# A change to a kernel

A Trainium2 kernel in raw Bass. Each change is traced through the code before it is run; then its result is given, and at the end why.

## The inputs

The reference program's inputs, by name, type and shape:

~~~text
x: float32 [16, 64, 256]
ctx_2048: float32 [16, 64, 256]
pos_BxS2: int32 [16, 64]
itok_BxS_4096_4607: int32 [16, 64]
mask_1xSxS2_ff0: float32 [1, 64, 64]
g_xattn: float32 [4]
g_ffn: float32 [4]
L0_xattn_Wi: float32 [768, 16]
L0_xattn_bi: float32 [16]
L0_xattn_Wf: float32 [768, 16]
L0_xattn_bf: float32 [16]
L0_xattn_ln_scale: float32 [256]
L0_ffn_w_gate: float32 [1024, 256]
L0_ffn_w_up: float32 [1024, 256]
L0_ffn_w_down: float32 [256, 1024]
L1_xattn_Wq: float32 [64, 64]
L1_xattn_bq: float32 [64]
L1_xattn_Wk: float32 [64, 64]
L1_xattn_bk: float32 [64]
L1_xattn_Wv: float32 [64, 64]
L1_xattn_bv: float32 [64]
L1_xattn_Wo: float32 [64, 64]
L1_xattn_bo: float32 [64]
L1_ffn_router_w: float32 [256, 8]
L1_ffn_gate_w: float32 [8, 256, 512]
L1_ffn_up_w: float32 [8, 256, 512]
L1_ffn_down_w: float32 [8, 512, 256]
L2_xattn_Wq: float32 [256, 2048]
L2_xattn_bq: float32 [2048]
L2_xattn_Wk: float32 [256, 512]
L2_xattn_bk: float32 [512]
L2_xattn_Wv: float32 [256, 512]
L2_xattn_bv: float32 [512]
L2_xattn_Wo: float32 [2048, 256]
L2_xattn_qn_w: float32 [128]
L2_xattn_kn_w: float32 [128]
L2_ffn_gate_w: float32 [16, 256]
L2_ffn_expert_up_w: float32 [16, 352, 256]
L2_ffn_expert_down_w: float32 [16, 256, 176]
L2_ffn_shared_up_w: float32 [704, 256]
L2_ffn_shared_down_w: float32 [256, 352]
L3_xattn_Wq: float32 [2048, 256]
L3_xattn_Wk: float32 [512, 256]
L3_xattn_Wv: float32 [512, 256]
L3_xattn_Wo: float32 [256, 2048]
L3_xattn_q_norm_w: float32 [128]
L3_xattn_k_norm_w: float32 [128]
L3_ffn_w_gate_up: float32 [2048, 256]
L3_ffn_w_proj: float32 [256, 1024]
~~~

## The kernel

This version passes the check below. Parts that the changes do not touch are left out, as marked.

~~~python
from contextlib import ExitStack
import numpy as np
import concourse.bass as bass
from concourse import mybir
F32 = mybir.dt.float32
BF16 = mybir.dt.bfloat16
I32 = mybir.dt.int32
ALU = mybir.AluOpType
ACT = mybir.ActivationFunctionType
AX = mybir.AxisListType
P = 128
B, S, D = 16, 64, 256
N = B * S
NT = N // P
KC = D // P
# ... lines 16 to 22 left out
        self.sem, self.n = sem, 0
# ... lines 24 to 29 left out
        self.nc, self.at, self.end = nc, start, end
    def __call__(self, name, shape, dt):
        size = int(np.prod(shape[1:])) * (2 if dt == BF16 else 4)
        self.at = (self.at + 63) // 64 * 64
# ... lines 34 to 39 left out
        self.sem, self.start = sem, start
    def at(self, n):
        return self.sem, self.start + n
def bc(ap, axis, n):
    v = ap.unsqueeze(axis)
    shape = list(v.shape)
    shape[axis] = n
    return v.broadcast_to(shape)
def program(nc, a):
    ctx = ExitStack()
    with ctx:
        def sb(name, shape, dt=F32):
            return ctx.enter_context(nc.sbuf_tensor(name, shape, dt))
        def sem(name):
            return ctx.enter_context(nc.semaphore(name))
        xt = sb("x_tok", [P, NT, D])
# ... lines 56 to 65 left out
        gates = sb("gates", [P, 8])
# ... lines 67 to 75 left out
        ps = ctx.enter_context(nc.psum_tensor("psum", [P, 8, 512], F32))
        psb = ps[:, :, :].bitcast(BF16)
        dve_step, act_step, pool_step = Chain(sem("dve_step")), Chain(sem("act_step")), Chain(sem("pool_step"))
# ... lines 79 to 113 left out
        def ln_tiles(e, first, last):
            own = slice(first, last)
            for i in range(first, last):
                ins = e.bn_stats(st6[:, i, :], xt[:, i, :])
            dve_step(e, ins)
            for i in range(first, last):
                ins = e.bn_aggr(mv[:, i, :], st6[:, i, :])
            dve_step(e, ins)
            dve_step(e, e.tensor_scalar(ve[:, own], mv[:, own, 1], LN_EPS, None, ALU.add))
            rsqrt(e, dve_step, rstd[:, own], ve[:, own], [last - first])
            for i in range(first, last):
                e.tensor_scalar(yt[:, i, :], xt[:, i, :], mv[:, i, 0:1], rstd[:, i:i + 1],
                                ALU.subtract, ALU.mult).then_inc(y_ready, 1)
        def ln_dve(e):
            ln_tiles(e, 0, NT)
        def turn_pe(e, turn, src, ln=0):
# ... lines 130 to 167 left out
        def setup_sync(e):
# ... lines 169 to 173 left out
            e.dma_start(gates[:, 0:4], a["g_xattn"].unsqueeze(0).broadcast_to([P, 4])).then_inc(loaded, 16)
            e.dma_start(gates[:, 4:8], a["g_ffn"].unsqueeze(0).broadcast_to([P, 4])).then_inc(loaded, 16)
            e.dma_start(ct[:, :, :], a["ctx"].rearrange("(t p) d -> p t d", p=P)).then_inc(loaded, 16)
            e.dma_start(xt[:, :, :], a["x"].rearrange("(t p) d -> p t d", p=P)).then_inc(loaded, 16)
# ... lines 178 to 180 left out
        def setup_pe(e):
            e.wait_ge(loaded, LOADED)
            turn_pe(e, 0, ct)
            e.sem_inc(stage_done, 1)
            e.wait_ge(yT_ps, 4)
            e.wait_ge(stage_done, 4)
        def setup_act(e):
# ... lines 188 to 195 left out
            e.sem_inc(trig_f, 1)
# ... lines 197 to 200 left out
        def setup_dve(e):
# ... lines 202 to 212 left out
            e.sem_inc(trig_f, 1)
# ... lines 214 to 307 left out
        def l0_pe(e):
# ... lines 309 to 311 left out
            for bank, cols in ((4, slice(32, 64)), (5, slice(0, 32))):
                n = 0
                for kc in range(6):
                    src = (yTh, yTl) if kc < KC else (cTh, cTl)
# ... lines 316 to 379 left out
        def l0_act(e):
# ... lines 381 to 383 left out
            for n in range(4):
                cc, h2 = n // 2, n % 2
                e.activation(Qh[:, cc, h2, :], yTh[:, cc, :], ACT.Copy, scale=l0hm[:, h2:h2 + 1]).then_inc(l0_qb, 1)
# ... lines 387 to 389 left out
            e.activation(T_[:, :], T_[:, :], ACT.Ln, bias=1.0).then_inc(l0_l, 1)
            e.wait_ge(l0_m, 1)
            e.activation(fl[:, :, :, :].rearrange("p c g r -> p (c g r)"), ps[:, 4, 0:L0_T], ACT.Exp, scale=-1.0).then_inc(l0_e, 1)
            def f0_sum(n):
# ... lines 394 to 396 left out
                if n == 2:
                    e.wait_ge(f0_r, 3)
                    e.sem_inc(f0_su, 1)
            def f0_scaled(n):
                e.wait_ge(f0_sc, 1)
                e.activation(f0w[:, n, :], f0w[:, n, :], ACT.Identity, scale=f0c[:, 6 + n:7 + n], bias=f0c[:, 10:11]).then_inc(f0_r, 1)
            def f0_ternary(n):
                e.wait_ge(f0_r, 4 + n)
                e.activation(f0q[:, n, :], f0w[:, n, :], ACT.Sign, bias=f0c[:, 11:12]).then_inc(f0_q, 1)
# ... lines 406 to 427 left out
        def l0_dve(e):
# ... lines 429 to 437 left out
            e.sem_inc(l0_f, 1)
# ... lines 439 to 446 left out
            e.sem_inc(l0_md, 1)
# ... lines 448 to 454 left out
            def parts(g):
                own, t = slice(32 * g, 32 * g + 32), slice(g * L0_T, (g + 1) * L0_T)
# ... lines 457 to 463 left out
                e.sem_inc(l0_lh, 1)
# ... lines 465 to 470 left out
            def copied(i):
                e.wait_ge(l0_h, i + 1)
                if i == 3:
                    dve_step(e, e.tensor_scalar(f0c[:, 3:6], ps[:, 7, 500:503], 1.0 / (FF0 * D), 1e-5, ALU.mult, ALU.max))
                    dve_step(e, e.reciprocal(f0c[:, 6:9], f0c[:, 3:6]))
                    e.sem_inc(f0_sc, 1)
# ... lines 477 to 492 left out
            def variances(u):
# ... lines 494 to 499 left out
                e.sem_inc(l0_vr, 1)
            def residual(u):
                two = slice(2 * u, 2 * u + 2)
                rs, hv = l0rs[:, u, :], Hs[:, two, :, 0:DH0]
                full = [P, 2, NH0, DH0]
                if u < L0_U - 1:
                    e.wait_ge(l0_rs, u + 1)
                else:
                    rsqrt(e, dve_step, rs, l0v[:, u, :], [2 * NH0])
                dve_step(e, e.tensor_tensor(rs, rs, l0n[:, u, :], ALU.mult))
                dve_step(e, e.tensor_tensor(hv, hv, rs.rearrange(by_head, t=2).unsqueeze(3).broadcast_to(full), ALU.mult))
                dve_step(e, e.tensor_tensor(hv, hv, lnsc[:, :].rearrange("p (h d) -> p h d", h=NH0).unsqueeze(1).broadcast_to(full), ALU.mult))
                x = xt[:, two, :].rearrange("p t (h d) -> p t h d", h=NH0)
                dve_step(e, e.tensor_tensor(x, x, hv, ALU.add))
# ... lines 514 to 533 left out
        def l0_pool(e):
# ... lines 535 to 537 left out
            e.sem_inc(l0_va, 1)
# ... lines 539 to 660 left out
        def f0_act(e):
            e.activation(f0c[:, 15:16], f0c[:, 10:11], ACT.Silu)
            for cc in range(KC):
                e.wait_ge(f0_xp, cc + 1)
                e.activation(f0xT[:, cc, :], psb[:, cc, :], ACT.Copy).then_inc(f0_xT, 1)
            def silu(i):
# ... lines 667 to 671 left out
                e.activation(f0s[:, i % 2, :], ps[:, 0:2, :].rearrange("p a b -> p (a b)"), ACT.Silu, scale=f0k[:, 0, i:i + 1]).then_inc(f0_si, 1)
            def interT(i):
# ... lines 674 to 676 left out
                e.activation(f0T[:, i % 2, :, :].rearrange("p j t -> p (j t)"), ps[:, 6:8, :].rearrange("p a b -> p (a b)"), ACT.Copy).then_inc(f0_te, 1)
            def rounded(i):
# ... lines 679 to 681 left out
                e.activation(f0z32[:, i % 2, :], ps[:, 4:6, :].rearrange("p a b -> p (a b)"), ACT.Identity,
                             scale=f0m[:, 24 + i:25 + i], bias=f0c[:, 10:11]).then_inc(f0_rd, 1)
            def zT(i):
# ... lines 685 to 687 left out
                e.activation(f0zT[:, i % 2, :, :].rearrange("p j t -> p (j t)"), psb[:, 6, :], ACT.Copy).then_inc(f0_zt, 1)
# ... lines 689 to 699 left out
        def f0_dve(e):
# ... lines 701 to 708 left out
            e.sem_inc(f0_x, 1)
# ... lines 710 to 713 left out
            e.sem_inc(f0_x, 1)
# ... lines 715 to 719 left out
            e.sem_inc(f0_k, 1)
# ... lines 721 to 753 left out
            def residual(i):
                e.wait_ge(f0_o, i + 1)
                e.scalar_tensor_tensor(xt[:, i, :], ps[:, 0, 0:D], f0m[:, 16 + i:17 + i], xt[:, i, :], ALU.mult, ALU.add).then_inc(f0_ou, 1)
            for n in F0_STEPS:
# ... lines 758 to 763 left out
                if f0_tile(n, 2) is not None:
                    residual(n - 2)
                if f0_tile(n, -1) is not None:
                    butterflies(n + 1)
            e.wait_ge(f0_ou, NT)
            finish(e, 3)
        def f0_pool(e):
# ... lines 771 to 781 stand in the diff
        c1sel = m("c1_selectors", [P, 4, 4, P], BF16)
        c1one = m("c1_ones_rows", [P, P], BF16)
        c1on = m("c1_ones", [P, T1], BF16)
        c1R = m("c1_rope_terms", [P, 4, T1], F32)
        c1h = m("c1_qk_hi", [P, 2, 2, T1], BF16)
        c1l = m("c1_qk_lo", [P, 2, 2, T1], BF16)
        c1v = m("c1_values_1", [P, 2, 2, NH1, 32], F32)
        c1QK = m("c1_qk_stacked", [P, 3, 2, T1], BF16)
        c1Q4 = m("c1_q_and_max", [P, 2, T1], BF16)
# ... lines 791 to 798 stand in the diff
        c1_read = sem("c1_bank7_read")
        c1_sel = sem("c1_stacks_in_psum")
        c1_qk = sem("c1_stacks_ready")
        c1_sm = sem("c1_scores_in_psum")
        c1_mx = sem("c1_max_ready")
        c1_mc = sem("c1_max_columns_ready")
        c1_st = sem("c1_scoresT_in_psum")
        c1_p = sem("c1_probs_ready")
        c1_vr = sem("c1_values_ready")
# ... lines 808 to 820 stand in the diff
            i, r = n // NH1, n % NH1
# ... lines 822 to 829 stand in the diff
        def c1_group(n, lag):
            return (n - lag) // 4 if n >= lag and (n - lag) % 4 == 0 and n - lag < H1 else None
        def c1_steps():
            for n in range(C1_SLOTS):
                yield from c1_jobs(n)
                if c1_maxed(n) is not None:
                    yield "q4", c1_maxed(n)
        c1_order = list(c1_steps())
        for n, key in enumerate(c1_order):
            c1_events[key] = n + 1
        def c1_score_bank(n):
            return (0, 1, 5)[n % 3]
        def c1_sync(e):
# ... lines 843 to 849 stand in the diff
            e.dma_start(c1sel[:, :, :, :], a["c1_sel"]).then_inc(c1_in.sem, 16)
            e.dma_start(c1one[:, :], a["c1_one"]).then_inc(c1_in.sem, 16)
        C1_IN = 16 * 7
        def c1_bank7(e, what, idx):
            n = c1_events[what, idx] - 1
            if n:
                e.wait_ge(c1_read, n)
        def c1_pe(e):
            e.wait_ge(*c1_in.at(C1_IN))
            e.wait_ge(c1_z, 1)
            def project(what, i):
                c1_bank7(e, what, i)
                if what == "v":
                    for kt in range(2):
                        ins = e.matmul(ps[:, 7, kt * P:(kt + 1) * P], ct[:, i, kt * P:(kt + 1) * P], c1w[:, 4, :], start=True, stop=True)
                else:
                    w, src = (0, yt) if what == "q" else (2, ct)
                    if what == "q":
# ... lines 868 to 870 left out
                ins.then_inc(c1_full, 1)
            def stacks(u):
                i, g = u // 4, u % 4
                e.wait_ge(c1_hl, 2 * i + 2)
# ... lines 875 to 880 left out
                e.matmul(ps[:, 6, T1:2 * T1], c1one[:, :], c1on[:, :], start=False, stop=True).then_inc(c1_sel, 1)
            def queries_with_max(u):
# ... lines 883 to 891 left out
                ins.then_inc(c1_full, 1)
            def scores(n):
                u, r = n // 4, slice(32 * (n % 4), 32 * (n % 4) + 32)
                if n >= 3:
                    e.wait_ge(c1_mx, n - 2)
                for qt in range(2):
                    ins = e.matmul(ps[:, c1_score_bank(n), qt * T1:(qt + 1) * T1], c1QK[r, u % 3, 0, qt * P:(qt + 1) * P], c1QK[r, u % 3, 1, :],
                                   start=True, stop=True, tile_position=(32 * (n % 4), 0))
                ins.then_inc(c1_sm, 1)
            def scoresT(n):
                u, r = n // 4, slice(32 * (n % 4), 32 * (n % 4) + 32)
                if n % 4 == 0:
                    e.wait_ge(c1_read, c1_events["q4", u])
                if n >= 2:
                    e.wait_ge(c1_p, n - 1)
                for kt in range(2):
                    ins = e.matmul(ps[:, 2 + n % 2, kt * T1:(kt + 1) * T1], c1QK[r, u % 3, 1, kt * P:(kt + 1) * P], c1Q4[r, u % 2, :],
                                   start=True, stop=True, tile_position=(32 * (n % 4), 0))
                ins.then_inc(c1_st, 1)
            def values(u):
# ... lines 912 to 937 stand in the diff
                e.wait_ge(c1_dv, i + 1)
                e.matmul(ps[:, 7, 0:T1], c1w[:, 5, :], c1O[:, :], start=True, stop=True).then_inc(c1_full, 1)
            for n in range(C1_SLOTS):
                u, j = n // 4, n % 4
                for what, i in c1_jobs(n):
                    if what == "wo":
                        out_projected(i)
                    elif what == "num":
                        picked(i)
                    else:
                        project(what, i)
                if n == 0:
                    stacks(0)
                if n < H1:
                    if j == 0:
                        e.wait_ge(c1_qk, u + 1)
                    scores(n)
                if C1_EXP <= n < H1 + C1_EXP:
                    scoresT(n - C1_EXP)
                if c1_maxed(n) is not None:
# ... lines 958 to 965 stand in the diff
        def c1_act(e):
            def stacks(u):
                e.wait_ge(c1_sel, u + 1)
                if u >= 3:
                    e.wait_ge(c1_st, 4 * (u - 2))
                e.activation(c1QK[:, u % 3, :, :], ps[:, 6, :].rearrange("p (r t) -> p r t", r=2), ACT.Copy).then_inc(c1_qk, 1)
            def queries_with_max(u):
                e.wait_ge(c1_full, c1_events["q4", u])
                if u >= 2:
                    e.wait_ge(c1_st, 4 * (u - 1))
                e.activation(c1Q4[:, u % 2, :], ps[:, 7, 0:T1], ACT.Copy).then_inc(c1_read, 1)
            def exponentials(n):
                e.wait_ge(c1_st, n + 1)
                if n >= 8 and n % 4 == 0:
# ... lines 980 to 996 stand in the diff
                if C1_EXP <= n < H1 + C1_EXP:
# ... lines 998 to 1017 stand in the diff
            e.sem_inc(c1_z, 1)
            def project(what, i):
                e.wait_ge(c1_full, c1_events[what, i])
# ... lines 1021 to 1029 stand in the diff
                    return
                r = 0 if what == "q" else 1
                if i:
                    e.wait_ge(c1_hl, 2 * i + r - 1)
                for t in range(2):
# ... lines 1035 to 1055 stand in the diff
                xv = c1X[:, u % 2, :, :].rearrange("p q (j r) -> p q j r", r=32)
                if u >= 2:
                    e.wait_ge(c1_full, c1_events["q4", u - 2])
                dve_step(e, e.tensor_scalar(xv[:, :, :, 24], mv_, -1.0, None, ALU.mult))
                dve_step(e, e.scalar_tensor_tensor(xv[:, :, :, 25], mv_, -1.0, xv[:, :, :, 24], ALU.mult, ALU.subtract))
                e.sem_inc(c1_mc, 1)
# ... lines 1062 to 1072 stand in the diff
                    e.tensor_reduce(c1M[:, u % 2, j, :], ps[:, c1_score_bank(n), :].rearrange("p (q t) -> p q t", q=2), AX.X, ALU.max).then_inc(c1_mx, 1)
# ... lines 1074 to 1082 stand in the diff
                r = 0 if what == "q" else 1
                e.wait_ge(c1_read, c1_events[what, i])
                pool_step(e, e.tensor_tensor(c1R[:, 2 * r, :], c1R[:, 2 * r, :], c1R[:, 2 * r + 1, :], ALU.add))
                if i >= 2:
# ... lines 1087 to 1097 stand in the diff
        s_lx = sem("moe_exp_in")
        s_ex = sem("moe_exp_ready")
        s_cw = sem("moe_combine_ready")
        s_ct = sem("moe_combineT_in_psum")
        s_cr = sem("moe_combineT_ready")
        s_w = [sem(f"moe_w_loaded{i}") for i in range(5)]
        M2_SHARED = 3
        def moe(tag, k, ln, turn, experts, chunks, group, route, use, loads_before):
# ... lines 1106 to 1161 left out
            def split_hi(e, q, s, it):
# ... lines 1163 to 1165 left out
                e.activation(wh[:, s, :], wr[:, s, :], ACT.Copy).then_inc(s_wh, 1)
# ... lines 1167 to 1173 left out
            def pe(e):
# ... lines 1175 to 1189 left out
                def down(n, s, half, b, first):
                    e.wait_ge(s_hl, n + 1)
                    for j in range(4):
# ... lines 1193 to 1195 left out
                        for x, (l, r) in enumerate(((hh, wh), (hl, wh), (hh, wl))):
                            ins = e.matmul(o, l[:, b, t], r[:, s, 2 * D:3 * D], start=(first and i % 2 == 0 and x == 0), stop=False,
                                           skip_group_check=True)
                    ins.then_inc(s_d, 1)
                def body(it):
                    for n_ in range(steps):
                        s, half = n_ // 2, n_ % 2
# ... lines 1203 to 1233 left out
            def act(e):
                turn_act(e, turn, yTh, yTf)
                e.sem_inc(s_lx, 1)
# ... lines 1237 to 1240 left out
                def body(it):
                    for n_ in range(steps):
                        s, half = n_ // 2, n_ % 2
# ... lines 1244 to 1255 left out
                        e.activation(hh[:, n_ % hb, :], hf[:, n_ % hb, :], ACT.Copy).then_inc(s_hh, 1)
# ... lines 1257 to 1259 left out
            def dve(e):
# ... lines 1261 to 1264 left out
                def shared_h(n):
# ... lines 1266 to 1269 left out
                    e.scalar_tensor_tensor(hf[:, n % hb, :], ps[:, 5, :], gates[:, 6:7], sg[:, n % 2, :], ALU.mult, ALU.mult).then_inc(s_m1, 1)
                    e.wait_ge(s_m1, n + 1)
                    e.sem_inc(s_m2, 1)
                route(e, ps[:, 7, 0:NT * experts].rearrange("p (t n) -> p t n", t=NT), cw, rt, big, lvl, use, shared_h)
                e.sem_inc(s_cw, 1)
                e.wait_ge(s_ct, use + 1)
                src = ps[0:32, 6:8, :].rearrange("p a b -> p (a b)")
                for part in range(3):
                    dve_step(e, e.tensor_copy(c2_[:, :], src))
                    if part < 2:
                        dve_step(e, e.tensor_tensor(c1_[:, :], src, c2_[:, :], ALU.subtract))
                        src = c1_[:, :]
                    dve_step(e, e.tensor_copy(cwT[32 * part:32 * part + 32, :], c2_[:, :]))
                e.sem_inc(s_cr, 1)
# ... lines 1284 to 1301 left out
            def pool(e):
                for q in range(2):
                    split_lo(e, q, q, 0)
                def body(it):
                    for n_ in range(steps):
                        s, half = n_ // 2, n_ % 2
# ... lines 1308 to 1330 left out
        def route_grouped(e, lg, cw, rt, big, lvl, use, shared_h):
# ... lines 1332 to 1340 left out
            e.sem_inc(s_lx, 1)
# ... lines 1342 to 1399 left out
        FI = 1024
# ... lines 1401 to 1441 left out
        def f3_load(e, r):
            src = a["f3_proj"] if r == 2 else a["f3_gate_up"][r * FI:(r + 1) * FI, :]
            e.dma_start(f3w.rearrange("p (t c) -> p t c", c=FI if r == 2 else D), src.rearrange("(t p) c -> p t c", p=P)).then_inc(f3_in, 16)
# ... lines 1445 to 1467 left out
        def m1_pe(e, context_pe):
# ... lines 1469 to 1495 left out
            def gate_up(t):
                own = e.value_load(m1ei[0:1, t:t + 1], min_val=0, max_val=7 * W1)
# ... lines 1498 to 1537 left out
        def m1_act(e, context_act):
            for b in range(4):
                cc, th = b % 2, b // 2
                e.wait_ge(yT_ps, 8 + b + 1)
                e.activation(m1yT[:, cc, th * HALF:(th + 1) * HALF], ps[:, b, :], ACT.Copy).then_inc(yTh_ready, 1)
            def f3_part(n):
                r, part = n // 3, n % 3
                if part == 0:
# ... lines 1546 to 1548 left out
                    e.activation(f3b, f3w, ACT.Copy).then_inc(f3_b, 1)
# ... lines 1550 to 1556 left out
            e.activation(m1pr[:, :], m1mx[:, :], ACT.Exp, scale=-1.0).then_inc(m1_ex.sem, 1)
            for n in range(3):
                f3_part(n)
            def hT(t):
# ... lines 1561 to 1563 left out
                e.activation(m1hT[:, t % 2, :, :], ps[:, 5, :].rearrange("p (c t) -> p c t", c=4), ACT.Copy).then_inc(m1_ht.sem, 1)
# ... lines 1565 to 1579 left out
        def m1_dve(e):
            ln_tiles(e, NT - 1, NT)
            e.sem_inc(yTl_ready, 1)
# ... lines 1583 to 1590 left out
            e.sem_inc(m1_mx.sem, 1)
# ... lines 1592 to 1595 left out
            e.sem_inc(m1_one.sem, 1)
# ... lines 1597 to 1608 left out
            e.sem_inc(m1_slot.sem, 1)
# ... lines 1610 to 1613 left out
            e.sem_inc(m1_slot.sem, 1)
# ... lines 1615 to 1779 left out
        def a2_context_act(e):
            a2_tokens_copied(e, 0)
            for x in range(NT + A2_EARLY_V):
                i, r = x % NT, x // NT
                own = a2v[:, i, :, :].rearrange("p j d -> p (j d)") if r else a2kw[:, i, :]
                e.wait_ge(*a2_kp.at(x + 1))
                e.activation(own, ps[:, x % 4, :], ACT.Copy).then_inc(a2_cr, 1)
        def a2_pe(e):
# ... lines 1788 to 1842 left out
            def out_and_squares(n):
# ... lines 1844 to 1854 left out
                for k in range(4):
                    if g is not None:
# ... lines 1857 to 1859 left out
                        ins = e.matmul(ps[:, 7, at_:at_ + 1], a2qs[:, g % 4, s_:s_ + P], onesf[:, 0:1], start=(c == 0 and k == 0), stop=True,
                                       skip_group_check=True)
                        if k == 3:
                            ins.then_inc(a2_sp.sem, 1)
                    if u is not None:
                        h = 4 * c + k
                        ins = e.matmul(ps[:, 7, 0:D], a2at[:, i % 2, h, :, :], a2wo[:, h, :], start=(h == 0 and g is None), stop=(h == HQ - 1),
                                       skip_group_check=True)
# ... lines 1868 to 1890 left out
        def a2_act(e):
# ... lines 1892 to 1907 left out
            def exponentials(w):
                e.wait_ge(*a2_mx.at(w + 1))
                for c in range(8):
                    own = a2sc[:, w % 3, c * S:(c + 1) * S]
# ... lines 1912 to 1930 left out
        def a2_dve(e):
# ... lines 1932 to 1939 left out
            def queries(g):
# ... lines 1941 to 1945 left out
                bias = bc(a2c[:, 4 * j:4 * j + 4], 1, 2).unsqueeze(3).broadcast_to([P, 2, 4, S])
# ... lines 1947 to 1960 left out
            def outT(w):
                i, hb = w // 2, w % 2
                e.wait_ge(*a2_op.at(w + 1))
                if i >= 2:
                    e.wait_ge(*a2_wp.at(i - 1))
                for b2 in range(2):
                    for j in range(2):
                        h = 8 * hb + 4 * j
                        ins = e.tensor_scalar(a2at[:, i % 2, h:h + 4, b2, :],
                                              ps[:, 1 + 2 * b2, j * 256:(j + 1) * 256].rearrange("p (h t) -> p h t", h=4),
                                              a2c[:, 20 + 2 * hb + j:21 + 2 * hb + j], None, ALU.add)
                ins.then_inc(a2_o.sem, 1)
# ... lines 1973 to 1997 left out
            def residual(i):
                e.wait_ge(*a2_wp.at(i + 1))
                e.scalar_tensor_tensor(xt[:, i, :], ps[:, 7, 0:D], gates[:, 2:3], xt[:, i, :], ALU.mult, ALU.add).then_inc(a2_res.sem, 1)
# ... lines 2001 to 2026 left out
        def a2_pool(e):
            pool_step(e, e.memset(a2half[:, :], -0.5))
            for n in A2_SLOTS:
# ... lines 2030 to 2041 left out
                if a2_unit(n, 1) is not None:
# ... lines 2043 to 2045 left out
                    e.tensor_tensor(v, v, bc(a2sm[:, w % 3, :], 2, S), ALU.mult).then_inc(a2_p.sem, 1)
# ... lines 2047 to 2116 left out
        def a3_pe(e):
# ... lines 2118 to 2178 left out
            def out_and_squares(n):
# ... lines 2180 to 2190 left out
                for k in range(4):
                    if g is not None:
# ... lines 2193 to 2195 left out
                        ins = e.matmul(ps[:, 7, at_:at_ + 1], a3qs[:, g % 4, s_:s_ + P], onesf[:, 0:1], start=(c == 0 and k == 0), stop=True,
                                       skip_group_check=True)
                        if k == 3:
                            ins.then_inc(a3_sp.sem, 1)
                    if u is not None:
                        h = 4 * c + k
                        ins = e.matmul(ps[:, 7, 0:D], a3at[:, i % 2, h, :, :], a3wo[:, h, :], start=(h == 0 and g is None), stop=(h == HQ - 1),
                                       skip_group_check=True)
# ... lines 2204 to 2228 left out
        def a3_act(e):
            for r in range(2):
                for b in range(4):
                    cc, th = b % 2, b // 2
                    e.wait_ge(*a3_xp.at(4 * r + b + 1))
                    e.activation(a3tok[cc][:, 8 * th:8 * th + 8, r, :], ps[:, 4 * r + b, :].rearrange("p (b t) -> p b t", t=S), ACT.Copy).then_inc(a3_x.sem, 1)
            def queries(g):
# ... lines 2236 to 2242 left out
                e.activation(a3f[64:128, g % 2, :], ps[0:64, 6, :], ACT.Copy).then_inc(a3_qf.sem, 1)
            def probsT(u):
# ... lines 2245 to 2247 left out
                e.activation(a3pt[:, u % 2, :], ps[:, 2, :], ACT.Copy).then_inc(a3_pT.sem, 1)
            def keysT(b):
# ... lines 2250 to 2252 left out
                e.activation(a3kt[:, b % 3, :, :], ps[:, 5, :].rearrange("p (j t) -> p j t", j=HK), ACT.Copy).then_inc(a3_kT.sem, 1)
            def exponentials(u):
# ... lines 2255 to 2257 left out
                for p_ in range(4):
                    c = (u % 4) * 4 + p_
                    ins = e.activation(a3sc[:, u % 3, p_ * P:(p_ + 1) * P], ps[:, u % 2, p_ * P:(p_ + 1) * P], ACT.Exp, bias=a3mx[:, u % 3, p_:p_ + 1],
                                       scale=a3rq[:, u // 4 % 2, c:c + 1], accum_out=a3sm[:, u % 3, p_:p_ + 1])
                ins.then_inc(a3_ex.sem, 1)
            def key_squares(b):
# ... lines 2264 to 2266 left out
                e.activation(a3ksq[:, :], ps[:, 4, :], ACT.Square, scale=float(1.0 / np.sqrt(np.float32(HD)))).then_inc(a3_k2.sem, 1)
            def values(b):
# ... lines 2269 to 2271 left out
                e.activation(a3v[:, b % 3, :, :], ps[:, 5, :].rearrange("p (j d) -> p j d", j=HK), ACT.Copy).then_inc(a3_vr.sem, 1)
# ... lines 2273 to 2286 left out
        def a3_dve(e):
# ... lines 2288 to 2328 left out
            def outT(u):
                b, hb = u // 2, u % 2
                e.wait_ge(*a3_op.at(u + 1))
                if b >= 4:
                    e.wait_ge(*a3_wp.at(b // 2 - 1))
                e.tensor_copy(a3at[:, b // 2 % 2, 8 * hb:8 * hb + 8, b % 2, :], ps[:, 3, :].rearrange("p (h t) -> p h t", h=8)).then_inc(a3_o.sem, 1)
            def keys_rotated(b):
# ... lines 2336 to 2341 left out
                e.sem_inc(a3_ks.sem, 1)
# ... lines 2343 to 2348 left out
                e.sem_inc(a3_kr.sem, 1)
                dve_step(e, e.tensor_tensor(a3k1[:, :], a3k1[:, :], a3k2[:, :], ALU.add))
            def keys_normed(b):
# ... lines 2352 to 2354 left out
                e.tensor_tensor(a3kn[:, b % 2, :].rearrange("p (j d) -> p j d", j=HK), a3k1[:, :].rearrange("p (j d) -> p j d", j=HK),
                                bc(a3rk[:, b % 2, :], 2, HD), ALU.mult).then_inc(a3_kn.sem, 1)
                e.wait_ge(*a3_kn.at(b + 1))
            def inverted_sums(u):
                e.wait_ge(*a3_ex.at(u + 1))
                e.reciprocal(a3sm[:, u % 3, :], a3sm[:, u % 3, :]).then_inc(a3_sm.sem, 1)
            def residual(i):
                e.wait_ge(*a3_wp.at(i + 1))
                e.scalar_tensor_tensor(xt[:, i, :], ps[:, 7, 0:D], gates[:, 3:4], xt[:, i, :], ALU.mult, ALU.add).then_inc(a3_res.sem, 1)
# ... lines 2364 to 2387 left out
        def a3_pool(e):
            pool_step(e, e.memset(a3half[:, :], -0.5))
            for n in A3_SLOTS:
# ... lines 2391 to 2402 left out
                if a3_unit(n, 0) is not None:
                    v = a3sc[:, n % 3, :].rearrange("p (h t) -> p h t", h=4)
                    e.wait_ge(*a3_sm.at(n + 1))
                    e.tensor_tensor(v, v, bc(a3sm[:, n % 3, :], 2, P), ALU.mult).then_inc(a3_p.sem, 1)
# ... lines 2407 to 2439 left out
        def f3_pe(e):
# ... lines 2441 to 2443 left out
            def down(n, c, half, b, first):
                e.wait_ge(f3_hl, n + 1)
                e.wait_ge(f3_sl, n + 1)
                for j in range(4):
                    i = 4 * half + j
                    t = slice(j * P, (j + 1) * P)
                    for x, l in enumerate((f3qh, f3ql)):
                        e.matmul(ps[:, 6, i:i + 1], l[:, b, t], onesb[:, 0:1], start=(first and i == 0 and x == 0), stop=False,
                                 skip_group_check=True)
# ... lines 2453 to 2456 left out
            def body(it):
                fresh = isinstance(it, int)
                for n_ in range(F3_STEPS):
                    n, half = F3_STEPS * it + n_, n_ % 2
# ... lines 2461 to 2478 left out
        def f3_act(e):
            turn_act(e, 4, yTh)
            def body(it):
                fresh = isinstance(it, int)
                for n_ in range(F3_STEPS):
# ... lines 2484 to 2491 left out
                    e.activation(f3hh[:, n_, :], f3h[:, n_, :], ACT.Copy).then_inc(f3_hh, 1)
# ... lines 2493 to 2548 left out
        def _(e):
# ... lines 2550 to 2553 left out
            e.dma_start(a["out"].rearrange("(t p) d -> p t d", p=P), xt[:, :, :]).then_inc(x_stored, 16)
# ... lines 2555 to 2576 left out
    return (np.ascontiguousarray(v, dtype=np.float32).view(np.uint32) >> 16).astype(np.uint16)
def constants():
# ... lines 2579 to 2583 left out
    c["l0_head_masks"] = (p[:, None] // 16 % 2 == np.arange(2)[None, :]).astype(np.float32)
    r = p % 32
    c["l0_delta"] = (r[:96, None] % 16 == np.arange(16)[None, :]).astype(np.float32)
    c["l0_part_factors"] = np.stack([r < 16, r >= 16, -1.0 * (r >= 16)], 1).astype(np.float32)
    t, s = p % S, np.arange(512) % S
    c["l0_causal"] = bf16_bits(np.where(s[None, :] >= t[:, None], 0.0, NEG))
    h = np.ones((1, 1), np.float32)
# ... lines 2591 to 2593 left out
    d = p % 8
    theta = (1.0 / 10000.0 ** (np.arange(0, 4, 2, dtype=np.float32) / 4)).astype(np.float32)
    angle = (np.arange(D, dtype=np.float32)[None, :] * theta[d % 2][:, None]).astype(np.float32)
    turned = (d < 4)[:, None]
    sign = np.where(d < 2, -1.0, 1.0)[:, None]
    c["c1_rope"] = np.stack([np.where(turned, np.cos(angle), 1.0), np.where(turned, sign * np.sin(angle), 0.0)]).astype(np.float32)
    sel = np.zeros((P, 4, 4, P), np.float32)
# ... lines 2601 to 2607 stand in the diff
    c["c1_sel"] = bf16_bits(sel)
    one = np.zeros((P, P), np.float32)
# ... lines 2610 to 2616 stand in the diff
    row = np.concatenate([np.arange(8, 0, -1), np.arange(64) % 8 != 0, np.arange(15)])
    c["m1_tables"] = np.tile(np.pad(row, (0, 96 - len(row))).astype(np.float32), (P, 1))
    c["m1_earlier"] = (p[:, None] < p[None, :]).astype(np.float32)
    c["m1_zeros"] = np.zeros((P, D), np.float32)
    c["m2_rows"] = bf16_bits(np.arange(96)[:, None] % 32 == np.where(np.arange(25 * P) < 3 * P, 31, np.arange(-3 * P, 22 * P) // 176)[None, :])
    return c
def moe_chunks(gate, up, down):
    n = -(-gate.shape[1] // P)
    pad = n * P - gate.shape[1]
    gate, up = (np.pad(w, ((0, 0), (0, pad))).reshape(KC, P, n, P).transpose(2, 1, 0, 3).reshape(n, P, D) for w in (gate, up))
    down = np.pad(down, ((0, pad), (0, 0))).reshape(n, P, D)
    return np.pad(np.concatenate([gate, up, down], 2), ((0, 2), (0, 0), (0, 0)))
def layout(i):
    f = {k: np.asarray(v) for k, v in i.items()}
    o = {"x": f["x"].reshape(N, D), "ctx": f["ctx_2048"].reshape(N, D), "g_xattn": f["g_xattn"], "g_ffn": f["g_ffn"]}
    wi, wf = f["L0_xattn_Wi"], f["L0_xattn_Wf"]
    o["l0_gates"] = np.concatenate([wi, wi, wf, wf], 1)
    o["l0_bias"] = np.stack([np.tile(f["L0_xattn_b" + n], 8) for n in "if"], 1)
# ... lines 2635 to 2641 left out
    wq, wk, wv, wo = (f["L1_xattn_W" + n] for n in "qkvo")
    o["c1_w"] = np.stack([blocks(w) for w in (wq, wq[turn], wk, wk[turn], wv, wo)])
    bq, bk, bv, bo = (f["L1_xattn_b" + n] for n in "qkvo")
# ... lines 2645 to 2691 left out
~~~

## The check

Each version is built for the chip and then run in the instruction-level simulator with its race detector on. The run must end, and the outputs must be finite and agree with the reference within bounds. A version can fail by a data race, a semaphore race, a deadlock, NaN or inf, wrong values, a read of memory that it has not written, or a refusal by the build. The simulator fills memory that was never written with NaN and refuses most reads of bytes that still belong to an earlier tile.

## Change 1, to the kernel above

~~~diff
--- before.py
+++ after.py
@@ -771,11 +771,12 @@
             finish(e, 3)
         NH1, DH1, T1 = 16, 8, D
         C1_EXP = 7
-        C1_PV, C1_DEN, C1_NS = 11, 13, 6
+        C1_PV = 11
+        C1_GROUP = (0, 2, 1, 3)
         U1 = NT * 4
         m = Map(nc, ARENA, END - 7 * 12 * 1024)
         c1w = m("c1_w_blocks", [P, 6, P], F32)
-        c1pick = m("c1_pick_rows", [P, 2, 32], F32)
+        c1pick = m("c1_pick_rows", [P, 2, 2, 32], F32)
         c1b = m("c1_biases", [P, 6], F32)
         c1bv = m("c1_bias_v", [P, P], F32)
         c1rt = m("c1_rope", [P, 2, T1], F32)
@@ -791,8 +792,10 @@
         c1M = m("c1_max", [P, 2, 4, 2], F32)
         c1X = m("c1_max_columns", [P, 2, 2, P], BF16)
         c1P = m("c1_probs", [P, 8, 2, T1], F32)
-        c1N = m("c1_outT_and_sum", [P, C1_NS, T1], F32)
+        c1N = m("c1_outT_and_sum", [P, 2, T1], F32)
+        c1ND = m("c1_outT_and_sum_rows", [P, 2, T1], F32)
         c1D = m("c1_sum_reciprocals", [P, T1], F32)
+        c1T = m("c1_gated", [P, T1], F32)
         c1O = m("c1_outT", [P, T1], F32)
         c1_in = Turn(loaded, LOADED)
         c1_full = sem("c1_bank7_full")
@@ -808,13 +811,14 @@
         c1_hl = sem("c1_qk_parts_ready")
         c1_pv = sem("c1_outT_in_psum")
         c1_ev = sem("c1_outT_copied")
-        c1_sd = sem("c1_sum_in_psum")
-        c1_de = sem("c1_sums_copied")
+        c1_iv = sem("c1_sums_inverted")
         c1_dv = sem("c1_outT_normalised")
         c1_z = sem("c1_zeroed")
+        c1_vz = sem("c1_values_zeroed")
+        c1_x = sem("c1_x_ready")
         c1_events = {}
         H1 = 4 * U1
-        C1_SLOTS = H1 + NH1
+        C1_SLOTS = H1 + NH1 + 1
         def c1_jobs(n):
             if n == 0:
                 return [("q", 0), ("k", 0), ("v", 0)]
@@ -822,8 +826,10 @@
             jobs = []
             if i + 1 < NT and r in (3, 6, 10):
                 jobs.append(({3: "q", 6: "k", 10: "v"}[r], i + 1))
-            if i >= 1 and r in (11, 14):
-                jobs.append(({11: "num", 14: "wo"}[r], i - 1))
+            if i >= 1 and r == 11:
+                jobs.append(("num", i - 1))
+            if i >= 2 and r == 0:
+                jobs.append(("wo", i - 2))
             return jobs
         def c1_maxed(n):
             return n // 4 - 1 if n % 4 == 1 and 5 <= n <= H1 + 1 else None
@@ -843,7 +849,7 @@
             e.wait_ge(stage_done, 12)
             e.wait_ge(trig_in, 80)
             e.dma_start(c1w[:, :, :], a["c1_w"].rearrange("n p m -> p n m")).then_inc(c1_in.sem, 16)
-            e.dma_start(c1pick[:, :, :], a["c1_pick"]).then_inc(c1_in.sem, 16)
+            e.dma_start(c1pick[:, :, :, :], a["c1_pick"]).then_inc(c1_in.sem, 16)
             e.dma_start(c1b[:, :], a["c1_b"]).then_inc(c1_in.sem, 16)
             e.dma_start(c1bv[:, :], a["c1_bv"].unsqueeze(0).broadcast_to([P, P])).then_inc(c1_in.sem, 16)
             e.dma_start(c1rt[:, :, :], a["c1_rope"].rearrange("n p m -> p n m")).then_inc(c1_in.sem, 16)
@@ -912,26 +918,23 @@
                 i, g = u // 4, u % 4
                 if g == 0:
                     e.wait_ge(c1_vr, i + 1)
+                    if i:
+                        e.wait_ge(c1_ev, i)
                 e.wait_ge(c1_p, 4 * u + 4)
-                if u:
-                    e.wait_ge(c1_ev, u)
-                if g == 0 and i:
-                    e.wait_ge(c1_de, i)
+                region = slice(g // 2 * T1, (g // 2 + 1) * T1)
                 for kt in range(2):
                     for j in range(4):
-                        ins = e.matmul(ps[32 * j:32 * j + 32, 4, 0:T1], c1v[:, i % 2, kt, 4 * g + j, :], c1P[:, (4 * u + j) % 8, kt, :],
-                                       start=(kt == 0), stop=(kt == 1), skip_group_check=True, tile_position=(0, 32 * j))
+                        ins = e.matmul(ps[32 * j:32 * j + 32, 4, region], c1v[:, i % 2, kt, 4 * C1_GROUP[g] + j, :], c1P[:, (4 * u + j) % 8, kt, :],
+                                       start=(g % 2 == 0 and kt == 0), stop=(g % 2 == 1 and kt == 1), skip_group_check=True, tile_position=(0, 32 * j))
                 ins.then_inc(c1_pv, 1)
-            def sums(u):
-                i, g = u // 4, u % 4
-                e.wait_ge(c1_ev, u + 1)
-                e.matmul(ps[32 * g:32 * g + 32, 4, T1:2 * T1], c1pick[:, 1, :], c1N[:, u % C1_NS, :], start=True, stop=True,
-                         skip_group_check=True, tile_position=(0, 32 * g)).then_inc(c1_sd, 1)
             def picked(i):
                 c1_bank7(e, "num", i)
-                for g in range(4):
-                    ins = e.matmul(ps[32 * g:32 * g + 32, 7, 0:T1], c1pick[:, 0, :], c1N[:, (4 * i + g) % C1_NS, :], start=True, stop=True,
-                                   skip_group_check=True, tile_position=(0, 32 * g))
+                e.wait_ge(c1_ev, i + 1)
+                for what in range(2):
+                    for g in range(4):
+                        q = C1_GROUP[g]
+                        ins = e.matmul(ps[32 * q:32 * q + 32, 7, what * T1:(what + 1) * T1], c1pick[:, g % 2, what, :], c1N[:, g // 2, :],
+                                       start=True, stop=True, skip_group_check=True, tile_position=(0, 32 * q))
                 ins.then_inc(c1_full, 1)
             def out_projected(i):
                 c1_bank7(e, "wo", i)
@@ -958,8 +961,6 @@
                     queries_with_max(c1_maxed(n))
                 if c1_group(n, C1_PV) is not None:
                     values(c1_group(n, C1_PV))
-                if c1_group(n, C1_DEN) is not None:
-                    sums(c1_group(n, C1_DEN))
                 if j == 2 and u + 1 < U1:
                     stacks(u + 1)
             finish(e, 4, e.matmul(ps[:, 0, 0:1], identb[:, :], identb[:, 0:1], start=True, stop=True))
@@ -980,17 +981,21 @@
                     e.wait_ge(c1_pv, n // 4 - 1)
                 e.activation(c1P[:, n % 8, :, :], ps[:, 2 + n % 2, :].rearrange("p (k t) -> p k t", k=2), ACT.Exp,
                              scale=float(1.0 / np.sqrt(np.float32(DH1)))).then_inc(c1_p, 1)
-            def outT(u):
-                e.wait_ge(c1_pv, u + 1)
-                if u >= C1_NS:
-                    e.wait_ge(c1_full, c1_events["num", (u - C1_NS) // 4])
-                    e.wait_ge(c1_sd, u - C1_NS + 1)
-                e.activation(c1N[:, u % C1_NS, :], ps[:, 4, 0:T1], ACT.Copy).then_inc(c1_ev, 1)
-            def sums(i):
-                e.wait_ge(c1_sd, 4 * i + 4)
+            def outT(i):
+                e.wait_ge(c1_pv, 4 * i + 4)
+                if i:
+                    e.wait_ge(c1_full, c1_events["num", i - 1])
+                e.activation(c1N[:, :, :], ps[:, 4, :].rearrange("p (r t) -> p r t", r=2), ACT.Copy).then_inc(c1_ev, 1)
+            def rows(i):
+                e.wait_ge(c1_full, c1_events["num", i])
                 if i:
                     e.wait_ge(c1_dv, i)
-                e.activation(c1D[:, :], ps[:, 4, T1:2 * T1], ACT.Copy).then_inc(c1_de, 1)
+                e.activation(c1ND[:, :, :], ps[:, 7, :].rearrange("p (r t) -> p r t", r=2), ACT.Copy).then_inc(c1_read, 1)
+            def gated(i):
+                e.wait_ge(c1_full, c1_events["wo", i])
+                if i:
+                    e.wait_ge(c1_x, i)
+                e.activation(c1T[:, :], ps[:, 7, 0:T1], ACT.Identity, scale=gates[:, 1:2], bias=c1b[:, 5:6]).then_inc(c1_read, 1)
             for n in range(C1_SLOTS):
                 if n == 0:
                     stacks(0)
@@ -998,20 +1003,22 @@
                     exponentials(n - C1_EXP)
                 if c1_maxed(n) is not None:
                     queries_with_max(c1_maxed(n))
-                if c1_group(n, C1_PV + 1) is not None:
-                    outT(c1_group(n, C1_PV + 1))
-                if n >= NH1 and n % NH1 == 9:
-                    sums(n // NH1 - 1)
+                for what, i in c1_jobs(n):
+                    if what == "num":
+                        rows(i)
+                    elif what == "wo":
+                        gated(i)
+                if n >= NH1 and n % NH1 == 8:
+                    outT(n // NH1 - 1)
                 if n % 4 == 2 and n // 4 + 1 < U1:
                     stacks(n // 4 + 1)
             e.wait_ge(c1_p, 4 * U1)
             e.wait_ge(c1_qk, U1)
-            e.wait_ge(c1_ev, U1)
+            e.wait_ge(c1_read, c1_events["wo", NT - 1])
             finish(e, 4)
         def c1_dve(e):
             dve_step(e, e.memset(c1X[:, :, :, :], 0.0))
             dve_step(e, e.memset(c1on[:, :], 1.0))
-            dve_step(e, e.memset(c1v[:, :, :, :, :], 1.0))
             ln_dve(e)
             e.wait_ge(*c1_in.at(C1_IN))
             dve_step(e, e.tensor_scalar(c1b[:, 5:6], c1b[:, 4:5], gates[:, 1:2], None, ALU.mult))
@@ -1021,9 +1028,13 @@
                 if what == "v":
                     if i >= 2:
                         e.wait_ge(c1_pv, 4 * (i - 1))
-                    for kt in range(2):
-                        ins = e.tensor_tensor(c1v[:, i % 2, kt, :, 0:DH1], ps[:, 7, kt * P:(kt + 1) * P].rearrange("p (h d) -> p h d", h=NH1),
-                                              c1bv[:, :].rearrange("p (h d) -> p h d", h=NH1), ALU.add)
+                    else:
+                        e.wait_ge(c1_vz, 2)
+                    vv = ps[:, 7, 0:T1].rearrange("p (k h d) -> p k h d", k=2, h=NH1)
+                    bv = c1bv[:, :].rearrange("p (h d) -> p h d", h=NH1)
+                    for half in range(2):
+                        own = slice(8 * half, 8 * half + 8)
+                        ins = e.tensor_tensor(c1v[:, i % 2, :, own, 16 * half:16 * half + DH1], vv[:, :, own, :], bc(bv[:, own, :], 1, 2), ALU.add)
                     dve_step(e, ins)
                     e.sem_inc(c1_read, 1)
                     e.sem_inc(c1_vr, 1)
@@ -1035,21 +1046,12 @@
                     ins = e.scalar_tensor_tensor(c1R[:, 2 * r + t, :], ps[:, 7, t * T1:(t + 1) * T1], c1b[:, 2 * r + t:2 * r + t + 1],
                                                  c1rt[:, t, :], ALU.add, ALU.mult)
                 ins.then_inc(c1_read, 1)
-            def invert(i):
-                e.wait_ge(c1_de, i + 1)
-                dve_step(e, e.reciprocal(c1D[:, :], c1D[:, :]))
-            def normalise(i):
-                e.wait_ge(c1_full, c1_events["num", i])
+            def invert(i, part):
+                own = slice(part * P, (part + 1) * P)
+                e.wait_ge(c1_read, c1_events["num", i])
                 if i:
-                    e.wait_ge(c1_full, c1_events["wo", i - 1])
-                dve_step(e, e.tensor_tensor(c1O[:, :], ps[:, 7, 0:T1], c1D[:, :], ALU.mult))
-                e.sem_inc(c1_read, 1)
-                e.sem_inc(c1_dv, 1)
-            def residual(i):
-                e.wait_ge(c1_full, c1_events["wo", i])
-                dve_step(e, e.scalar_tensor_tensor(xt[:, i, :], ps[:, 7, 0:T1], gates[:, 1:2], xt[:, i, :], ALU.mult, ALU.add))
-                e.sem_inc(c1_read, 1)
-                dve_step(e, e.tensor_scalar(xt[:, i, :], xt[:, i, :], c1b[:, 5:6], None, ALU.add))
+                    e.wait_ge(c1_dv, i)
+                e.reciprocal(c1D[:, own], c1ND[:, 1, own]).then_inc(c1_iv, 1)
             def max_columns(u):
                 e.wait_ge(c1_mx, 4 * u + 4)
                 mv_ = c1M[:, u % 2, :, :].rearrange("p j q -> p q j")
@@ -1062,11 +1064,7 @@
             for n in range(C1_SLOTS):
                 u, j = n // 4, n % 4
                 for what, i in c1_jobs(n):
-                    if what == "wo":
-                        residual(i)
-                    elif what == "num":
-                        normalise(i)
-                    else:
+                    if what in ("q", "k", "v"):
                         project(what, i)
                 if n < H1:
                     e.wait_ge(c1_sm, n + 1)
@@ -1074,9 +1072,12 @@
                     if j == 3:
                         max_columns(u)
                 if n == H1 + 1:
-                    ln_tiles(e, 0, NT - 1)
-                if n >= NH1 and n % NH1 == 10:
-                    invert(n // NH1 - 1)
+                    e.wait_ge(c1_x, NT - 2)
+                    ln_tiles(e, 0, NT - 2)
+                if n >= NH1 and n % NH1 in (12, 13):
+                    invert(n // NH1 - 1, n % NH1 - 12)
+            e.wait_ge(c1_x, NT - 1)
+            ln_tiles(e, NT - 2, NT - 1)
             finish(e, 4)
         def c1_pool(e):
             def parts(what, i):
@@ -1087,11 +1088,26 @@
                     e.wait_ge(c1_full, c1_events["q4", 4 * (i - 2) + 3])
                 pool_step(e, e.tensor_copy(c1h[:, i % 2, r, :], c1R[:, 2 * r, :]))
                 e.tensor_tensor(c1l[:, i % 2, r, :], c1R[:, 2 * r, :], c1h[:, i % 2, r, :], ALU.subtract).then_inc(c1_hl, 1)
+            def normalise(i):
+                e.wait_ge(c1_iv, 2 * i + 2)
+                if i:
+                    e.wait_ge(c1_full, c1_events["wo", i - 1])
+                e.tensor_tensor(c1O[:, :], c1ND[:, 0, :], c1D[:, :], ALU.mult).then_inc(c1_dv, 1)
+            def residual(i):
+                e.wait_ge(c1_read, c1_events["wo", i])
+                e.tensor_tensor(xt[:, i, :], xt[:, i, :], c1T[:, :], ALU.add).then_inc(c1_x, 1)
+            pool_step(e, e.memset(c1v[:, :, :, :, :], 0.0))
+            for half in range(2):
+                e.memset(c1v[:, :, :, 8 * half:8 * half + 8, 16 * half + DH1:16 * half + 2 * DH1].rearrange("p b k h d -> p (b k) h d"), 1.0).then_inc(c1_vz, 1)
             for n in range(C1_SLOTS):
                 for what, i in c1_jobs(n):
                     if what in ("q", "k"):
                         parts(what, i)
-            e.wait_ge(c1_hl, 2 * NT)
+                    elif what == "wo":
+                        residual(i)
+                if n >= NH1 and n % NH1 == 13:
+                    normalise(n // NH1 - 1)
+            e.wait_ge(c1_x, NT)
             finish(e, 4)
         s_in = sem("moe_loaded")
         s_lg = sem("moe_logits_in_psum")
@@ -2601,7 +2617,7 @@
     for g in range(4):
         for j in range(4):
             for k in range(8):
-                src = 8 * (4 * g + j) + k
+                src = 8 * (4 * (0, 2, 1, 3)[g] + j) + k
                 for block, (q, key) in enumerate(((0, 2), (0, 3), (1, 2))):
                     sel[src, q, g, 32 * j + 8 * block + k] = 1
                     sel[src, key, g, 32 * j + 8 * block + k] = 1
@@ -2610,7 +2626,7 @@
     one[0, 24::32] = one[0, 25::32] = 1
     c["c1_one"] = bf16_bits(one)
     r = np.arange(32)
-    c["c1_pick"] = np.stack([p[:, None] == 32 * (r // 8) + r % 8, p[:, None] == 32 * (r // 8) + 8], 1).astype(np.float32)
+    c["c1_pick"] = np.stack([p[:, None] == 32 * (r // 8) + at + r % 8 for at in (0, 8, 16, 24)], 1).astype(np.float32).reshape(P, 2, 2, 32)
     row = np.concatenate([np.arange(8, 0, -1), (np.arange(4)[None, :] < np.arange(4)[:, None]).ravel(),
                           (np.arange(16)[None, :] < np.arange(16)[:, None]).ravel()])
     c["moe_tables"] = np.tile(np.pad(row, (0, 512 - len(row))).astype(np.float32), (P, 1))
~~~

### Trace

1. Diff in order.
- Constants: `C1_GROUP = (0, 2, 1, 3)`; `c1pick` becomes [P,2,2,32]; `c1N` shrinks from 6 to 2 slots; `c1ND`, `c1T` are new.
- Semaphores: `c1_sd`, `c1_de` leave; `c1_iv`, `c1_vz`, `c1_x` arrive. `C1_SLOTS` = 128+16+1 = 145.
- Jobs: "wo" moves to r==0 for i-2. The pick DMA has the new shape.
- PE: `values` accumulates pairs of groups in bank 4; `sums` is gone; `picked` writes both halves of bank 7.
- ACT: `outT(i)`, `rows(i)`, `gated(i)` replace the old copies.
- DVE: the c1v memset leaves, the value write is two halves, `invert` comes in two parts, and LN is split 6 + 1.
- Pool: c1v memsets, `normalise`, `residual`.
- Host: selector order and pick rows.

2. Job ranges. NT=8, H1=128. "num" occurs at n = 16i+27: 27 for i=0 and 139 for i=7. "wo" occurs at n = 32+16i: 32, 48, ..., 144 for i=7. The last needs n=144, and range(145) includes it. `outT` runs at n=24...136, `invert` at 28/29...140/141, and `normalise` at 29...141. All eight i appear everywhere. `c1_events` is derived from the same `c1_jobs`, so the numbering follows.

3. Bank 4 accumulation. For u=0 (g=0), region 0:256, `start` is true at kt=0 for each j, so quadrant j is cleared and written; kt=1 adds. For g=1, start is false and the region is the same, so it adds. g=2 starts in 256:512. Does that start destroy region 0? The Trainium skill's PSUM page states that `first_mm` clears bits over the bank × quadrant, not data. Region 0 receives no later add within this i, so its numbers stand. The next overwrite is g=0 of i+1, behind `e.wait_ge(c1_ev, i)` with the new i, meaning the previous tile's `outT` is complete. The removed per-u wait on `c1_ev` guarded a region reused each u; now only a new i reuses anything already being read.

4. Do the two groups sharing rows mix? g=0 uses heads 0-3 and g=1 heads 8-11; g=2 uses 4-7 and g=3 12-15. Value columns are `16 * half:16 * half + DH1`: 0:8 for heads 0-7, 16:24 for heads 8-15. Ones are at 8:16 and 24:32 respectively; all else is the zero memset. A head therefore adds zero to the other's columns. The sum of probabilities lands in rows 8..15 or 24..31.

5. Pick rows. The stack over at = 0, 8, 16, 24 gives [P,4,32], reshaped so that [0]=(0,8), [1]=(16,24). `c1pick[:, g % 2, what, :]` takes numerator 0 and denominator 8 for even g, 16 and 24 for odd g, with source `c1N[:, g // 2, :]`. Output quadrant q = C1_GROUP[g], so row 32q+8j+k is head 4q+j, matching the `c1_w` block order as before. The selector loop uses the same permutation `(0, 2, 1, 3)[g]`, so scores of group g belong to those heads. `queries_with_max` is mostly unprinted, but takes its selection from the same table as far as the lines show.

6. c1v initialisation. Pool zeros everything through `pool_step`, then two disjoint ones memsets add to `c1_vz`. DVE waits `c1_vz` 2 for i=0,1 before writing. For i>=2, `c1_pv` 4(i-1) protects the buffer: i=2 needs values(3) complete. PE reads after `c1_vr`. The ones memset merges b and k: strides 1024 and 512 elements, count 2 each, mergeable, leaving three free dims. The DVE add has operands [P,2,8,8]; only `vv` is PSUM, and three free dims with a broadcast also occur in the l0 residual. Both are legal.

7. Bank 7 handoff. PE waits `c1_read` at the previous event's number before each write after the first. Num: `rows` waits `c1_full`, reads 512 columns (all written: 2 halves × 4 quadrants) and increments `c1_read` once. Wo: `gated` increments once. DVE no longer reads either, so there is no double count. `c1_read` has DVE and ACT as sources; can the increments swap? Event m+1 fills only after read m, so each value has one source.

8. Buffers down the chain, i=0 then i=1. `outT(1)` waits `c1_full` of num 0, so picked(0) has finished with c1N. `rows(1)` waits `c1_dv` 1: normalise(0) has read c1ND[0], and since it waited `c1_iv` 2, both reciprocals have read c1ND[1]. `invert(1)` waits `c1_dv` 1 before rewriting c1D. `normalise(1)` waits `c1_iv` 4 and full of wo 0, so c1O is free. `gated(1)` waits `c1_x` 1 before rewriting c1T. `residual(i)` waits `c1_read` of wo i. i=7 repeats with `c1_dv` 7, `c1_iv` 16 and `c1_x` 7. The reciprocals have no wait between them but touch disjoint columns.

9. The bias: c1b[:,5:6] is written by DVE and now read by ACT. Is it ordered? gated(0) waits PE's wo 0, which waits `c1_dv`, which follows DVE's `invert`, later than that `dve_step`. The sum xt + (ps·g + b·g) equals the old one up to rounding. ACT writes SBUF; Pool's operands are all SBUF, so Pool never touches PSUM.

10. Deadlock search. Slot 27: PE picked(0) needs `c1_ev` 1. ACT's outT(0) at slot 24 needs `c1_pv` 4, from PE slot 23. ACT's exponentials(20) precedes rows(0) and needs scoresT(20) of PE slot 27, which waits only on q4 5, read at slot 25. Slot 32: PE out_projected(0) needs Pool slot 29, which needs DVE 28/29, which need `c1_read` of num 0 (ACT 27) and scores(29). Pool's earlier jobs at 19 and 22 are parts for i=2. Pool residual(0) needs ACT slot 32; ACT first does exponentials(25), needing scoresT(25) in PE slot 32, which does not wait on gated. q4 7 at slot 33 waits for it, by then reachable. Tail: DVE at n=129 waits `c1_x` 6, residual(5), Pool slot 112, whose inputs precede 129. DVE proceeds to 140/141, Pool normalise(7), PE wo 7 at 144, ACT, Pool `c1_x` 8. The cycle is absent.

11. LN. Tiles 0-5 follow `c1_x` 6; tile 6 follows `c1_x` 7; tile 7 stays in `m1_dve`. Residual(7) is now on Pool, and only `e.wait_ge(c1_x, NT)` before Pool's `finish(e, 4)` covers it. The body of `finish` is left out; `c1_sync` waiting `stage_done` 12 and `setup_pe` waiting 4 are consistent with a four-engine barrier, which would order tile 7. yt rewriting at n=129 comes after q 7's projection (slot 99). Y_ready totals remain 8.

12. Space: -4096 +2048 +1024 +256 = -768 bytes per partition. One semaphore more; the total cannot be counted from the printed lines.

13. Weighing. No fault followed from the printed lines. The riskiest new accesses are the shared bank 4 accumulation, closed by the per-pair `start` and `wait_ge(c1_ev, i)`, and Pool's write of xt tile 7 ahead of DVE's LN, closed by Pool's `c1_x` wait before `finish`. The expectation is that the version passes.

Verdict before the run: it passes the check (chance of passing: 86 in 100).

### Result

The version passed the check. It also gave the right result on a Trainium2 chip.

## Why change 1 passed

A near version failed with a data race:

~~~text
PsumBankConflict: PSUM bank conflict (core 0): PE WRITE(psum) and the earlier Activation READ(psum) both use PSUM bank 7, partitions 0-31, and nothing orders them: the earlier instruction is Activation instruction #113 and engine PE is only synchronized with Activation instructions through #112.
Prior Instruction I-8737 : ACT Activation wait:S[c1_bank7_full]>=16 out=[dt.float32@c1_outT_and_sum_rows_125_set:[[512, 128], [1, 512]]] in=[dt.float32@psum_set+3584:[[4096, 128], [1, 512]], 0, 1, 0] func=ActivationFunctionType.Copy  update:S[c1_rows_copied]++1
[cut]
~~~

From that version to this one:

~~~diff
--- before.py
+++ after.py
@@ -812,10 +812,8 @@
         c1_pv = sem("c1_outT_in_psum")
         c1_ev = sem("c1_outT_copied")
-        c1_de = sem("c1_rows_copied")
         c1_iv = sem("c1_sums_inverted")
         c1_dv = sem("c1_outT_normalised")
         c1_z = sem("c1_zeroed")
         c1_vz = sem("c1_values_zeroed")
-        c1_t = sem("c1_gated_ready")
         c1_x = sem("c1_x_ready")
         c1_events = {}
@@ -993,12 +991,10 @@
                 if i:
                     e.wait_ge(c1_dv, i)
-                e.activation(c1ND[:, :, :], ps[:, 7, :].rearrange("p (r t) -> p r t", r=2), ACT.Copy).then_inc(c1_de, 1)
-                e.sem_inc(c1_read, 1)
+                e.activation(c1ND[:, :, :], ps[:, 7, :].rearrange("p (r t) -> p r t", r=2), ACT.Copy).then_inc(c1_read, 1)
             def gated(i):
                 e.wait_ge(c1_full, c1_events["wo", i])
                 if i:
                     e.wait_ge(c1_x, i)
-                e.activation(c1T[:, :], ps[:, 7, 0:T1], ACT.Identity, scale=gates[:, 1:2], bias=c1b[:, 5:6]).then_inc(c1_t, 1)
-                e.sem_inc(c1_read, 1)
+                e.activation(c1T[:, :], ps[:, 7, 0:T1], ACT.Identity, scale=gates[:, 1:2], bias=c1b[:, 5:6]).then_inc(c1_read, 1)
             for n in range(C1_SLOTS):
                 if n == 0:
@@ -1019,5 +1015,5 @@
             e.wait_ge(c1_p, 4 * U1)
             e.wait_ge(c1_qk, U1)
-            e.wait_ge(c1_t, NT)
+            e.wait_ge(c1_read, c1_events["wo", NT - 1])
             finish(e, 4)
         def c1_dve(e):
@@ -1053,5 +1049,5 @@
             def invert(i, part):
                 own = slice(part * P, (part + 1) * P)
-                e.wait_ge(c1_de, i + 1)
+                e.wait_ge(c1_read, c1_events["num", i])
                 if i:
                     e.wait_ge(c1_dv, i)
@@ -1099,5 +1095,5 @@
                 e.tensor_tensor(c1O[:, :], c1ND[:, 0, :], c1D[:, :], ALU.mult).then_inc(c1_dv, 1)
             def residual(i):
-                e.wait_ge(c1_t, i + 1)
+                e.wait_ge(c1_read, c1_events["wo", i])
                 e.tensor_tensor(xt[:, i, :], xt[:, i, :], c1T[:, :], ALU.add).then_inc(c1_x, 1)
             pool_step(e, e.memset(c1v[:, :, :, :, :], 0.0))
~~~

The change moves two bank 7 reads to ScalarE: `rows(i)` and `gated(i)`. PE may refill the bank once `c1_read` reaches the previous event. In this version the increment sits on the reading instruction: `e.activation(c1ND[:, :, :], ps[:, 7, :]..., ACT.Copy).then_inc(c1_read, 1)`, so the count means that the read has finished. `gated` does the same.

The near version put the instruction's increment on `c1_de` and then issued `e.sem_inc(c1_read, 1)`. The message fits: the Activation read waits for `S[c1_bank7_full]>=16` and updates only `S[c1_rows_copied]`, and PE is synchronized only through Activation #112, while the read is #113. Counting `c1_order` puts `("num", 0)` at event 16, so the reader is `rows(0)`. The PE write is not named; the next event is q4 6 at slot 29, so that write is likely the one.

The deciding rule is stated in the Trainium skill's PSUM page: the sequencer waits for dispatch, not completion, so the semaphore increment belongs on the engine instruction. The message confirms it for this checker. `invert` and `residual` now wait on `c1_read` at their event index, so one increment orders PE, DVE and Pool.

The trace in hindsight. The forecast was right. Step 7 came closest: it reached the bank 7 handoff and counted one increment per event. It never noted that the increment is attached to the activation, so its words fit the near version equally.

Step 10 is false in one place: scoresT(20) "waits only on q4 5". It also runs `e.wait_ge(c1_p, n - 1)`, here 19, met by exponentials(18) in ACT slot 25, so no cycle follows.

Step 5 leans on the unprinted body of `queries_with_max`, and step 11 on the unprinted body of `finish`. The pass settles both for this run, along with the semaphore total left open in step 12.

To carry over. When a PSUM bank's reader moves to another engine, check that the semaphore which releases the bank is incremented by the reading instruction itself or a later compute instruction of its engine, or by a drain or a `sem_inc` behind a wait for that instruction or behind a drain; a separate `sem_inc` right after it only follows dispatch.
